# A change to a kernel

A Trainium2 kernel in raw Bass. Each change is traced through the code before it is run; then its result is given, and at the end why.

## The inputs

From the reference program:

~~~python
kernel_name = 'mk_seq_postln_d1_jaxref_r4_95c1f3'
~~~

The reference program's inputs, by name, type and shape:

~~~text
L0_attn_x: float32 [8, 1024, 256]
L0_attn_w_q: float32 [256, 256]
L0_attn_s_q: float32 []
L0_attn_b_q: float32 [256]
L0_attn_w_k: float32 [256, 256]
L0_attn_s_k: float32 []
L0_attn_b_k: float32 [256]
L0_attn_w_v: float32 [256, 256]
L0_attn_s_v: float32 []
L0_attn_b_v: float32 [256]
L0_attn_w_o: float32 [256, 256]
L0_attn_s_o: float32 []
L0_attn_b_o: float32 [256]
L0_ffn_w_gate: float32 [704, 256]
L0_ffn_w_up: float32 [704, 256]
L0_ffn_w_down: float32 [256, 704]
~~~

## The kernel

This version passes the check below. Parts that the changes do not touch are left out, as marked.

~~~python
import itertools
import math
from contextlib import ExitStack
from dataclasses import dataclass
from typing import Callable
import concourse.bass as bass
from concourse import mybir
F32 = mybir.dt.float32
F32R = mybir.dt.float32r
BF16 = mybir.dt.bfloat16
ALU = mybir.AluOpType
ACT = mybir.ActivationFunctionType
AX = mybir.AxisListType
P = 128
BANK = 512
NB, S, H = 8, 1024, 256
T = NB * S
NH, D = 16, 16
I = 704
BLK = 16
HC = H // P
GH = 4
NG = NH // GH
AV = 32
GP = GH // 2
HALF = P // 2
PARTS_Q = (0, 0, 1)
PARTS_K = (0, 1, 0)
SLOTS = len(PARTS_Q)
DV = D + 1
NTILES = T // P
KR = SLOTS * D
KM = KR + 2
SCORE_ORDER = (1, 3, 0, 2)
ALONE_ORDER = (1, 0, 3, 2)
# ... lines 36 to 41 stand in the diff
SB = 16
MU = GH * (S // P)
AHEAD = 6
LEAD = 2 * AHEAD
BQ = 32
ARRIVED = 16 * 2 * (P // BQ)
# ... lines 48 to 64 left out
class At:
    def __init__(self, r, k, unroll):
        self.r, self.k, self.u = r, k, unroll
    def plus(self, d):
        return At(self.r, self.k + d, self.u)
    def lin(self, a, c=0):
        return a * self.k + c if self.r is None else self.r * (a * self.u) + (a * self.k + c)
    def slot(self, n):
        return self.k % n
    def turn(self, n, a, c=0):
        if self.r is None:
            return a * (self.k // n) + c
        return self.r * (a * (self.u // n)) + (a * (self.k // n) + c)
    def ok(self, n):
        return self.r is not None or 0 <= self.k < n
# ... lines 80 to 88 left out
def wait(eng, sem, n):
    if isinstance(n, int):
        if n > 0:
            eng.wait_ge(sem, n)
    else:
        assert n.min_val > 0
        eng.wait_ge(sem, n)
class Chain:
    def __init__(self, eng, sem, per_step, i):
        self.eng, self.sem, self.n, self.per, self.i = eng, sem, 0, per_step, i
# ... lines 99 to 106 left out
def max_column(u):
    half, pair, t = max_tile_at(u)
    return (half * GP + pair) * (S // P) + t
class MaximaOut:
    def __init__(self, turned_rows, mrow, turned, parted, arrived):
        self.turned_rows, self.mrow, self.turned, self.parted, self.arrived = turned_rows, mrow, turned, parted, arrived
    def turn(self, nc, dve, negmax, i):
        wait(dve, self.parted, i.lin(2))
        nc.vector.transpose(self.turned_rows[:, :], negmax[:, i.slot(RING)]).then_inc(self.turned, 1)
    def part(self, nc, pool, i):
        pool.wait_ge(self.turned, i.lin(1, 1))
        wait(pool, self.arrived, i.lin(ARRIVED))
# ... lines 119 to 122 left out
    def into_stack(self, sp, qs, i):
        sp.wait_ge(self.parted, i.lin(2, 2))
        for part in range(2):
            rows = qs[KR + part:P:HALF, i.slot(RING)].bitcast(F32).rearrange("a j (t b q) -> a (j t) b q", b=P // BQ,
                                                                             q=BQ)
            for b in range(P // BQ):
                sp.dma_start(rows[:, :, b, :], self.mrow[b * BQ:(b + 1) * BQ, part].bitcast(F32)
                             ).then_inc(self.arrived, 16)
def build(nc, x, w_q, s_q, b_q, w_k, s_k, b_k, w_v, s_v, b_v, w_o, s_o, b_o, w_gate, w_up, w_down, out):
    x_tok = x.rearrange("b s h -> (b s) h")
    out_tok = out.rearrange("b s h -> (b s) h")
# ... lines 134 to 139 stand in the diff
        local = lambda inner: lambda name, shape, dt=F32: inner.enter_context(nc.sbuf_tensor(name, shape, dt))
        ps = ctx.enter_context(nc.psum_tensor("ps", [P, 8, BANK], F32))
        ident = sb("ident", [P, P])
        wT = sb("wT", [P, 2, HC, H])
        s_all = sb("s_all", [P, 4])
        b_col = sb("b_col", [P, 2, HC])
        b_row = sb("b_row", [P, 2, H])
        amax_w = sb("amax_w", [P, 3, 8 * H // BLK])
        rcp_w = sb("rcp_w", [P, 3, 8 * H // BLK])
        numbers = sb("numbers", [P, 4])
        qs = sb("qs", [P, RING, GP, S], F32R)
        ks = sb("ks", [P, RING, GP, S], F32R)
# ... lines 152 to 155 left out
        craw = sb("craw", [P, QH, BANK])
        sums = sb("sums", [GH * SB, QH, BANK // SB])
        maxima_out = MaximaOut(turned_rows, mrow, sem("mrow_turned"), sem("mrow_parted"), sem("mrow_in"))
        qk_stored = [sem(f"qk_stored{j}") for j in range(2)]
        craw_ready = sem("craw_ready")
# ... lines 161 to 168 stand in the diff
        ffn_w_in = [sem(f"ffn_w_in{j}") for j in range(3)]
        qk_float = sem("qk_float")
        v_ready = sem("v_ready")
        wt_psum = sem("wt_psum")
        wt_ready = sem("wt_ready")
        wt_split = sem("wt_split")
        scales_done = sem("scales_done")
        with ExitStack() as inner:
            sbi = local(inner)
            vals = sbi("vals", [P, NTILES, NH, DV])
            first = project(nc, sbi, sem, x_tok, (w_q, w_k, w_v, w_o), (s_q, s_k, s_v, s_o), (b_q, b_k, b_v, b_o),
# ... lines 180 to 187 stand in the diff
        room = sb("room", [P, PR * GH * BANK])
        fq = sb("fq", [P, 3 * 4 * H])
        wd = sb("wd", [P, HC, I])
# ... lines 191 to 202 stand in the diff
            def _(sp):
                first.sync(sp)
                second.sync(sp)
                third.sync(sp, range(TILES_RUN))
# ... lines 207 to 226 left out
def project(nc, sb, sem, x_tok, ws, ss, bs, ffn_ws, amax_w, rcp_w, scales_done, qk_dram, vals, ps, ident, wT, s_all, b_col, b_row, numbers, weights_in,
            qk_consts_in, vo_consts_in, qs, ks, stack_in, negmax, maxima_out, qk_stored, qk_float, v_ready):
    C = BANK
    NCH = T // C
    TJ = C // P
# ... lines 232 to 235 left out
    MX, QK, VV = 2, 4, 6
# ... lines 237 to 240 left out
    xin = sb("xin", [P, 2, TJ, H])
# ... lines 242 to 255 left out
    x_in = [sem(f"x_in{j}") for j in range(2)]
# ... lines 257 to 274 left out
    def unit_at(u):
        group, n = divmod(u, MU)
# ... lines 277 to 284 left out
        return (At(None, k, 2) for k in range(NCH))
    def load_chunk(eng, i):
        eng.dma_start(xin[:, i.slot(2)], x_tok[bass.ds(i.lin(C), C), :].rearrange("(j p) h -> p j h", p=P)
                      ).then_inc(x_in[i.slot(2)], 16)
    def sync(sp):
# ... lines 290 to 306 left out
        def stage_weights(job):
            if job is None:
                return
            wait(sp, scales_done, 3 * job)
            src = (ffn_ws[2].rearrange("(c p) i -> p c i", p=P) if job == 2
                   else ffn_ws[job].rearrange("(j p) h -> p j h", p=I // 8))
            dst = staged(job).rearrange("p (c i) -> p c i", c=src.shape[1])
            sp.dma_start(dst, src).then_inc(stage_in, 16)
        for i in chunks():
# ... lines 316 to 319 left out
            for m in range(4):
                sp.wait_ge(qk_split, i.lin(4, m + 1))
                half = qk_dram[m // 2].rearrange("t b (c p) n -> b c p t n", p=P)
                half = half[bass.ds(i.turn(2, 1), 1), m % 2, :, :, i.slot(2) * C:(i.slot(2) + 1) * C]
                sp.dma_start(half.rearrange("b p t n -> (b p) t n"),
                             parts[:, i.slot(2), m].bitcast(F32)).then_inc(qk_stored[i.slot(2)], 16)
    def gpsimd(pool):
# ... lines 327 to 334 left out
        for m in range(2, 4):
            pool.dma_start(s_all[:, m:m + 1], ss[m].partition_broadcast(P)).then_inc(vo_consts_in, 16)
            pool.dma_start(b_row[:, m - 2], bs[m].partition_broadcast(P)).then_inc(vo_consts_in, 16)
        pool.wait_ge(ident_ready, 1)
        nc.gpsimd.memset(vals[:, 0:LAST, :, D:DV], 1.0).then_inc(v_ones, 1)
        for n, value in enumerate((EPS, -0.5, 1e-12, FLAT)):
            nc.gpsimd.memset(numbers[:, n:n + 1], value).then_inc(numbers_ready, 1)
        pool.wait_ge(v_ones, 1)
        pool.wait_ge(numbers_ready, 4)
        for half in range(2):
# ... lines 345 to 348 left out
        nc.gpsimd.memset(vals[:, LAST:, :, D:DV], 1.0).then_inc(v_ones, 1)
        maxima_out.part(nc, pool, At(None, 0, RING))
    def tensor(pe):
        def weights_by_input(m):
# ... lines 353 to 355 left out
            for c in range(HC):
                for o in range(HC):
                    last = nc.tensor.transpose(ps[:, w_bank(m), c * H + o * P:c * H + (o + 1) * P],
                                               w_nat[:, m, o, c * P:(c + 1) * P], ident[:, :])
            last.then_inc(wT_psum, 1)
        def transpose_x(i):
            pe.wait_ge(x_in[i.slot(2)], i.turn(2, 16, 16))
            wait(pe, xT_ready, i.lin(1))
            for c in range(HC):
                for j in range(TJ):
                    last = nc.tensor.transpose(ps[:, c, j * P:(j + 1) * P],
                                               xin[:, i.slot(2), j, c * P:(c + 1) * P], ident[:, :])
            last.then_inc(xT_psum, 1)
        def max_unit(i, k):
# ... lines 370 to 372 left out
            group, t, pair, bank = unit_at(u)
            if u % MU == 0:
                pe.wait_ge(stack_in[group], LOADS)
            wait(pe, max_read, u)
            for half in range(2):
                rows = slice(half * HALF, half * HALF + KR)
                last = nc.tensor.matmul(ps[:, MX + half, :], qs[rows, group, pair, t * P:(t + 1) * P],
                                        ks[rows, group, pair, bank * BANK:(bank + 1) * BANK],
                                        start=True, stop=True)
            last.then_inc(max_psum, 1)
        def queries_and_keys(i, m):
            wait(pe, qk_float, i.lin(4, m - 1))
            for n, (a, b) in enumerate(PROJECTED):
# ... lines 386 to 388 left out
                for c in range(HC):
                    last = nc.tensor.matmul(ps[:, QK + m % 2, :], wqk[:, a, m // 2, c, (m % 2) * P:(m % 2 + 1) * P],
                                            x_half[:, i.slot(2), c, :], start=n == 0 and c == 0,
                                            stop=n == len(PROJECTED) - 1 and c == HC - 1)
            last.then_inc(qk_psum, 1)
        def values(i, j):
            if j % 2 == 0:
                wait(pe, v_ready, i.lin(2, j // 2 - 1))
            for c in range(HC):
                last = nc.tensor.matmul(ps[:, VV + j // 2, (j % 2) * H:(j % 2 + 1) * H],
                                        xT[:, i.slot(2), c, j * P:(j + 1) * P], wT[:, 0, c, :],
                                        start=c == 0, stop=c == HC - 1)
            if j % 2 == 1:
                last.then_inc(v_psum, 1)
# ... lines 403 to 439 left out
    def scalar(act):
        def copy_xT(i):
# ... lines 442 to 444 left out
            wait(act, v_psum, i.lin(2, -2))
            nc.scalar.activation(xh[:, i.slot(2)], ps[:, 0:2, :], ACT.Copy).then_inc(xh_ready, 1)
            nc.scalar.activation(xT[:, i.slot(2)], ps[:, 0:2, :], ACT.Copy).then_inc(xT_ready, 1)
        def copy_weights(m):
            act.wait_ge(wT_psum, m + 1)
            dst = wqk[:, 0, m] if m < 2 else wT[:, m - 2]
            nc.scalar.activation(dst, ps[:, w_bank(m), :].rearrange("p (c o) -> p c o", c=HC),
                                 ACT.Copy).then_inc(wT_ready, 1)
        def copy_qk(i, m):
            act.wait_ge(qk_psum, i.lin(4, m + 1))
            wait(act, qk_split, i.lin(4, m - 1))
# ... lines 456 to 465 left out
        for i in chunks():
# ... lines 467 to 470 left out
            wait(act, qk_stored[i.slot(2)], i.turn(2, 64))
# ... lines 472 to 480 left out
    def vector(dve):
        def take_max(i, k):
            u = units(i)[k]
            if u is not None:
                group, t, pair, bank = unit_at(u)
# ... lines 486 to 489 left out
        def whole_max(group, tiles, done):
            whole, first, second = (a.rearrange("p (h t) -> p h t", t=S // P)[:, :, 0:tiles]
                                    for a in (negmax[:, group], halfmax[:, group, 0], halfmax[:, group, 1]))
            dve.wait_ge(max_read, done)
# ... lines 494 to 507 left out
        def weight_scales(job):
# ... lines 509 to 516 left out
            nc.vector.tensor_scalar(amax_w[0:np_, job, 0:nb], amax_w[0:np_, job, 0:nb], 1.0 / 6.0, 1e-12,
                                    ALU.mult, ALU.max).then_inc(scales_done, 1)
            dve.wait_ge(scales_done, 3 * job + 2)
            nc.vector.reciprocal(rcp_w[0:np_, job, 0:nb], amax_w[0:np_, job, 0:nb]).then_inc(scales_done, 1)
        def values(i, n):
            dve.wait_ge(v_psum, i.lin(2, n + 1))
            for j in (2 * n, 2 * n + 1):
                last = nc.vector.scalar_tensor_tensor(
# ... lines 525 to 528 left out
            last.then_inc(v_ready, 1)
# ... lines 530 to 559 left out
def ffn_weight_jobs(wgu, wd):
    np_ = wgu.shape[0]
    return [(wgu[:, 0].rearrange("p j (n e) -> p (j n) e", e=BLK), np_, 8 * H // BLK),
            (wgu[:, 1].rearrange("p j (n e) -> p (j n) e", e=BLK), np_, 8 * H // BLK),
            (wd[:, :, :].rearrange("p c (n e) -> p (c n) e", e=BLK), P, HC * I // BLK)]
def invert_sums(nc, dve, i, sums, craw_stored, rden_ready):
    for qh in range(QH):
        dve.wait_ge(craw_stored[qh], i.lin(32, 32))
    nc.vector.reciprocal(sums[:, :, :], sums[:, :, :]).then_inc(rden_ready, 1)
def store_rden(sp, i, rden_dram, sums, rden_ready, rden_stored):
    sp.wait_ge(rden_ready, i.lin(1, 1))
    n = i.lin(1)
# ... lines 572 to 589 stand in the diff
    part = (PARTS_Q, PARTS_K)[side][j]
    for half in range(2):
        src = groups[part, bass.ds(i.lin(1), 1), half].rearrange("x d j n -> (x d) j n")
        at = half * HALF + j * D
        eng.dma_start(stack[at:at + D, n].bitcast(F32), src).then_inc(stack_in[n], 16)
def load_stacks(eng, i, qk_dram, qs, ks, stack_in):
    for side, stack in enumerate((qs, ks)):
        for j in range(len(PARTS_Q)):
# ... lines 598 to 604 stand in the diff
    SRING = 3
    MX, SC, PV = 0, 4, 7
    WB = I // 8
    FQ_PER_GROUP = 8
    FQ_STEPS = 6 * (2 * len(MIDS) + 5)
    prob = room[:, :].rearrange("p (r h n) -> p r h n", r=PR, h=GH)
    wgu = sb("wgu", [WB, 2, 8, H])
    max_psum = sem("max_psum")
    max_read = sem("max_read")
    score_psum = sem("score_psum")
# ... lines 615 to 620 stand in the diff
        eng.wait_ge(v_ready, 2 * (T // BANK))
    BARE = (NGR - 1) * ST - AHEAD
    BARE_BANKS = (0, 2, 3, 4)
    WT = 5
    PIECES = 2
    FILL_PE = {(NGR - 1) * ST + 2: (1, 0), (NGR - 1) * ST + 3: (1, 1),
               (NGR - 1) * ST + 6: (2, 0), (NGR - 1) * ST + 7: (2, 1)}
    FILL_ACT = {(NGR - 1) * ST + 6: (1, 1), (NGR - 1) * ST + 8: (2, 2), (NGR - 1) * ST + 11: (2, 1)}
    def number(i, s):
        return i.k * ST + s
# ... lines 631 to 648 left out
        return (At(None, k, RING) for k in range(-1, NGR))
    def maxima(i, s):
        if s < ST - AHEAD:
            return i.plus(1), 2 * (s + AHEAD)
        return i.plus(2), 2 * (s - (ST - AHEAD))
    def sync(sp):
        projections_done(sp)
        def store(i, qh):
            sp.wait_ge(craw_ready, i.lin(QH, qh + 1))
            n = i.lin(1)
            sp.dma_start(ctx_dram[bass.ds(n % NG, 1), :, bass.ds((n // NG) * S + qh * BANK, BANK)]
                         .rearrange("a p n -> (a p) n"), craw[:, qh]).then_inc(craw_stored[qh], 16)
            if qh == 0:
# ... lines 662 to 667 stand in the diff
                load_stacks(sp, i.plus(2), qk_dram, qs, ks, stack_in)
            if i.k == 0:
                for j in range(2):
                    sp.dma_start(wgu[:, j], ffn_ws[j].rearrange("(j p) h -> p j h", p=WB)).then_inc(ffn_w_in[j], 16)
# ... lines 672 to 689 stand in the diff
        def max_due(i, u):
            if u == 0:
                pe.wait_ge(stack_in[i.slot(RING)], i.turn(RING, LOADS, LOADS))
            wait(pe, max_read, item[i.k, u] - 1)
        def max_bank(i, u, bank):
            half, pair, t = max_tile_at(u)
            rows = slice(half * HALF, half * HALF + KR)
            return nc.tensor.matmul(ps[:, MX + 2 * (item[i.k, u] % 2) + bank, :],
                                    qs[rows, i.slot(RING), pair, t * P:(t + 1) * P],
                                    ks[rows, i.slot(RING), pair, bank * BANK:(bank + 1) * BANK],
                                    start=True, stop=True)
        def score_tile(i, s, n):
# ... lines 702 to 704 left out
            wait(pe, prob_ready, i.lin(ST * GH, scores_due(i, s, n)))
# ... lines 706 to 710 left out
            qh, kt = divmod(s, KT)
            pair, half = divmod(score_order(i, s)[n], 2)
# ... lines 713 to 717 left out
        def max_and_scores(j, u, ahead, first):
            if j is not None:
                max_due(j, u)
            for bank in range(QH):
                if j is not None:
                    last = max_bank(j, u, bank)
                    if bank == QH - 1:
                        last.then_inc(max_psum, 1)
                if ahead is not None:
                    score_tile(*ahead, first + bank)
        def values(i, s, half):
            qh, kt = divmod(s, KT)
            cols = slice(half * BANK // 2, (half + 1) * BANK // 2)
            if half == 0:
                pe.wait_ge(prob_ready, i.lin(ST * GH, (s + 1) * GH))
                if kt == 0:
                    wait(pe, craw_ready, i.lin(QH, qh))
                if i.k == 0 and s == 0:
                    pe.wait_ge(v_ready, 2 * (T // BANK))
            for h in range(GH):
                last = nc.tensor.matmul(ps[h * AV:h * AV + DV, PV, cols],
# ... lines 739 to 741 left out
            if half == 1:
                last.then_inc(pv_done, 1)
        def weights_across(n):
# ... lines 745 to 750 left out
            if piece == 0:
                wait(pe, wt_split, u)
            for j in range(4 * piece, 4 * piece + 4):
                last = nc.tensor.transpose(ps[:, WT + j // 4, (j % 4) * WB:(j % 4 + 1) * WB],
                                           wgu[:, m, j, c * P:(c + 1) * P], ident[0:WB, 0:WB])
            if piece == PIECES - 1:
                last.then_inc(wt_psum, 1)
# ... lines 758 to 782 left out
        for half in range(2):
            values(At(None, NGR - 1, RING), ST - 1, half)
    def scalar(act):
        def exps(i, s, tiles):
            wait(act, pv_done, i.lin(ST, s - (PR - 1)))
            for n in tiles:
                act.wait_ge(score_psum, i.lin(ST * GH, s * GH + n + 1))
                nc.scalar.activation(prob[:, prob_slot(i, s), score_order(i, s)[n], :],
                                     ps[:, score_bank(i, s, n), :],
                                     ACT.Exp, scale=float(D) ** -0.5).then_inc(prob_ready, 1)
        def copy_values(i, qh):
            act.wait_ge(pv_done, i.lin(ST, (qh + 1) * KT))
            wait(act, craw_stored[qh], i.lin(32))
            nc.scalar.activation(craw[:, qh], ps[:, PV, :], ACT.Copy).then_inc(craw_ready, 1)
        for i in groups():
            for s in range(ST):
                j, t = (i.plus(1), 0) if s == ST - 1 else (i, s + 1)
                before, qh = (i, s // KT - 1) if s else (i.plus(-1), QH - 1)
# ... lines 801 to 812 left out
    def vector(dve):
        def weights_across(u):
            m, c = divmod(u, HC)
            dve.wait_ge(wt_psum, u + 1)
# ... lines 817 to 819 left out
            nc.vector.tensor_copy(high, across).then_inc(wt_ready, 1)
            dve.wait_ge(wt_ready, u + 1)
            nc.vector.tensor_tensor(low, across, high.bitcast(F32), ALU.subtract).then_inc(wt_split, 1)
        for i in groups():
            if i.k < 0:
                continue
            for s in range(ST):
# ... lines 827 to 832 left out
                for u in (first, first + 1):
# ... lines 834 to 839 left out
                    if s == ST - AHEAD and u == 0 and i.ok(NGR - 1):
                        dve.wait_ge(max_read, item[i.k + 1, MU - 1] + 1)
                        maxima_out.turn(nc, dve, negmax, i.plus(1))
        fill.vector(dve, range(FILL))
    def gpsimd(pool):
        n = [0]
        group = [1]
        def link(ins):
            n[0] += 1
            ins.then_inc(fq_chain, 1)
# ... lines 850 to 858 stand in the diff
        for job in range(3):
            pool.wait_ge(ffn_w_in[job], 16)
        for job, half in itertools.product(range(3), range(2)):
            w, np_, nb = ffn_weight_jobs(wgu, wd)[job]
            nb = nb // 2
            blocks = slice(half * nb, (half + 1) * nb)
            w = w[:, blocks]
            norm, mag, tmp = (f[0:np_, 0:nb * BLK].rearrange("p (n e) -> p n e", e=BLK) for f in fq)
            rcp = rcp_w[0:np_, job, blocks].unsqueeze(2).to_broadcast([np_, nb, BLK])
            scale = amax_w[0:np_, job, blocks].unsqueeze(2).to_broadcast([np_, nb, BLK])
            link(nc.gpsimd.tensor_tensor(norm, w, rcp, ALU.mult))
            link(nc.gpsimd.tensor_scalar(w, norm, 0.0, 2.0, ALU.is_gt, ALU.mult))
            link(nc.gpsimd.tensor_tensor(norm, norm, norm, ALU.mult))
            for m, (mid, gain) in enumerate(MIDS):
                dst = mag if m == 0 else tmp
                link(nc.gpsimd.tensor_scalar(dst, norm, mid * mid, gain, ALU.is_gt, ALU.mult))
                if m:
                    link(nc.gpsimd.tensor_tensor(mag, mag, tmp, ALU.add))
            link(nc.gpsimd.tensor_tensor(w, w, mag, ALU.mult))
            link(nc.gpsimd.tensor_tensor(w, w, mag, ALU.subtract))
            link(nc.gpsimd.tensor_tensor(w, w, scale, ALU.mult))
        assert n[0] == FQ_STEPS
        while group[0] < NGR:
            next_maxima()
    return Programs(sync, gpsimd, tensor, scalar, vector)
# ... lines 884 to 891 stand in the diff
    centre = sb("centre", [P, 2, 2])
    bend_of_x = sb("bend_of_x", [P, H])
    bend_of_h = sb("bend_of_h", [P, I])
    xm = sb("xm", [P, H], BF16)
    xqT = sb("xqT", [P, 2, HC, P], F32R)
    blocks = sb("blocks", [P, 2, 3, NBH + NBX])
    hm = sb("hm", [P, 2, I], BF16)
    hg = sb("hg", [P, I])
# ... lines 900 to 915 stand in the diff
            at = taken[0]
            taken[0] = at + math.prod(shape)
            part = room[:, at:taken[0]]
# ... lines 919 to 925 stand in the diff
    x1 = take(U, H)
    xn = take(H)
    xg = take(H)
    xq = take(H)
    take = takes(room)
    sg = take(I)
# ... lines 932 to 938 stand in the diff
    sems = {name: sem(name) for name in names}
    stored = [sem(f"stored{j}") for j in range(2)]
    x_across = ps[:, HT + 1, H:2 * H]
    def due(eng, name, n):
        wait(eng, sems[name], min(n, NT) if isinstance(n, int) else n)
# ... lines 944 to 964 stand in the diff
                sp.dma_start(out_tok[bass.ds(t.lin(P), P), :], fin[:, t.slot(2)]
                             ).then_inc(stored[t.slot(2)], 16)
        for j in range(2):
            sp.wait_ge(stored[j], 16 * (NT // 2))
    def part_of(t, c):
        return slice(0, P) if c < IC - 1 else slice(t.slot(2) * HALF, (t.slot(2) + 1) * HALF)
    def across(t, c):
        if c < IC - 1:
            return slice(0, P), slice(c * P, (c + 1) * P)
# ... lines 974 to 984 stand in the diff
        def gate_and_up(t):
            due(pe, "xqT_ready", t.lin(1, 1))
            due(pe, "h_made", t.lin(1))
            for n0 in range(0, 2 * I, BANK):
                n1 = min(n0 + BANK, 2 * I)
                for n, (a, b) in enumerate(PRODUCTS):
                    for c in range(HC):
                        last = nc.tensor.matmul(ps[:, GU + n0 // BANK, 0:n1 - n0], xqT[:, a, c, :],
                                                wguT[:, b, c, n0:n1], start=n == 0 and c == 0,
                                                stop=n == len(PRODUCTS) - 1 and c == HC - 1)
                if n0 < I <= n1:
                    last.then_inc(sems["gate_psum"], 1)
            last.then_inc(sems["up_psum"], 1)
        def h_by_width(t):
            due(pe, "hq_ready", t.lin(1, 1))
            for c in (4, 5, 0, 1, 2, 3):
                rows, columns = across(t, c)
                last = nc.tensor.transpose(ps[rows, HT + c // 4, (c % 4) * P:(c % 4 + 1) * P],
                                           hq[:, columns], ident[:, :])
                if c in (3, IC - 1):
                    last.then_inc(sems["hT_psum"], 1)
        def wd_across(n):
            pe.wait_ge(wt_ready, 2 * HC + n)
            for c in (2 * n, 2 * n + 1):
                for tile in range(1 if c < IC - 1 else 2):
                    rows, columns = across(At(None, tile, U), c)
                    if tile == 1:
                        pe.wait_ge(craw_ready, QH * NGR)
                    for o in range(HC):
                        last = nc.tensor.transpose(
                            ps[rows, DN[tile], (c % 2) * H + o * P:(c % 2) * H + (o + 1) * P],
                            wd[:, o, columns], ident[:, :])
            last.then_inc(wt_psum, 1)
        def down(t):
            due(pe, "z_used", t.lin(1, -1))
            if t.k == 0:
                pe.wait_ge(wt_ready, 2 * HC + IC // 2)
            for c in (4, 0, 1, 2, 3):
                if c in (4, 0):
                    pe.wait_ge(sems["hT_ready"], t.lin(2, 1 if c == 4 else 2))
                last = nc.tensor.matmul(ps[:, DN[t.slot(2)], 0:H], hT[:, c, :], wdT[:, c, :],
                                        start=c == 4, stop=False)
            last.then_inc(sems["dn_read"], 1)
# ... lines 1028 to 1033 left out
        def x1_by_width(t):
            due(pe, "xq_ready", t.lin(1, 1))
            due(pe, "xqT_ready", t.lin(1))
            wait(pe, sems["hT_ready"], min(t.lin(2, 1 - 2 * 3), 2 * NT))
            for c in range(HC):
                last = nc.tensor.transpose(x_across[:, c * P:(c + 1) * P], xq[:, c * P:(c + 1) * P],
                                           ident[:, :])
            last.then_inc(sems["xt_psum"], 1)
        for i in each(ks):
            order = ((3, x1_by_width), (1, output_projection), (6, down), (3, gate_and_up), (5, h_by_width))
            if i.k == FILL:
                pe.wait_ge(wt_split, 2 * HC)
# ... lines 1046 to 1051 left out
    def scalar(act, ks, lags=range(9)):
# ... lines 1053 to 1057 left out
        def output(t):
            due(act, "rstd2_ready", t.lin(1, 1))
            shift(t, 1, "shift2_chain")
            wait(act, stored[t.slot(2)], t.turn(2, 16))
            nc.scalar.activation(fin[:, t.slot(2)], z[:, t.slot(2)], ACT.Identity, bias=centre[:, 1, 1:2],
                                 scale=rstd[:, 1, 1:2]).then_inc(sems["fin_ready"], 1)
        def x1_normal(t):
# ... lines 1065 to 1067 left out
            nc.scalar.activation(x1[:, t.slot(U)], y[:, :], ACT.Identity, bias=centre[:, 0, 1:2],
                                 scale=rstd[:, 0, 1:2]).then_inc(sems["x1_ready"], 1)
# ... lines 1070 to 1086 left out
        def bend_x(t):
# ... lines 1088 to 1092 left out
            nc.scalar.activation(xm[:, :], bend_of_x[:, :], ACT.Identity,
                                 bias=numbers[:, 3:4]).then_inc(sems["xm_ready"], 1)
        def bend_h(t):
# ... lines 1096 to 1101 left out
            nc.scalar.activation(hm[:, n], bend_of_h[:, :], ACT.Identity,
                                 bias=numbers[:, 3:4]).then_inc(sems["hm_ready"], 1)
        def copy_wd(n):
            act.wait_ge(wt_psum, 2 * HC + n + 1)
            whole = min(2, IC - 1 - 2 * n)
            last = nc.scalar.activation(wdT[:, 2 * n:2 * n + whole, :],
                                        ps[:, DN[0], 0:whole * H].rearrange("p (c o) -> p c o", o=H), ACT.Copy)
            for tile in range(0 if whole == 2 else 2):
                rows = part_of(At(None, tile, U), IC - 1)
                last = nc.scalar.activation(wdT[rows, IC - 1, :], ps[rows, DN[tile], H:2 * H], ACT.Copy)
            last.then_inc(wt_ready, 1)
# ... lines 1113 to 1124 left out
    def vector(dve, ks):
# ... lines 1126 to 1137 left out
        class Grid:
# ... lines 1139 to 1150 left out
            def add(self, bent):
                due(dve, bent, self.t.lin(1, 1))
                return nc.vector.tensor_tensor(self.norm, self.norm, self.magic, ALU.add)
        for i in each(ks):
            if i.k == RDEN_IN:
                invert_sums(nc, dve, At(None, NGR - 1, U), sums, craw_stored, rden_ready)
            t1, t2, t3, t4, t7 = (i.plus(-lag) for lag in (1, 2, 3, 4, 7))
# ... lines 1158 to 1169 left out
            if on3:
                due(dve, "xqT_high", t3.lin(1, 1))
                nc.vector.tensor_tensor(xqT[:, 1].rearrange("p c n -> p (c n)"), x_across,
                                        xqT[:, 0].rearrange("p c n -> p (c n)").bitcast(F32),
                                        ALU.subtract).then_inc(sems["xqT_ready"], 1)
            if on2 or on4:
                which = slice(0 if on4 else NBH, NBH + NBX if on2 else NBH)
                tops, scales, inverses = (blocks[:, i.slot(2), n, which] for n in range(3))
                scale(tops, scales)
                invert(scales, inverses)
            if on2:
                gx.divide().then_inc(sems["xn_ready"], 1)
            if on4:
# ... lines 1183 to 1192 stand in the diff
            if on2:
                gx.add("xm_ready").then_inc(sems["xsum_ready"], 1)
            if on1:
                due(dve, "stats1_ready", t1.lin(1, 1))
                due(dve, "rstd1_ready", t1.lin(1))
                nc.vector.bn_aggr(mv[:, 0], stats[:, 0]).then_inc(sems["mv1_ready"], 1)
            if on2:
                due(dve, "xsum_ready", t2.lin(1, 1))
                due(dve, "xq_ready", t2.lin(1))
                nc.vector.tensor_tensor(xg[:, :], xn[:, :], xm[:, :],
                                        ALU.subtract).then_inc(sems["xgrid_ready"], 1)
            if on7:
                due(dve, "dn_psum", t7.lin(1, 1))
                due(dve, "fin_ready", t7.lin(1, -1))
                nc.vector.tensor_tensor(z[:, t7.slot(2)], ps[:, DN[t7.slot(2)], 0:H], x1[:, t7.slot(U)],
                                        ALU.add).then_inc(sems["z_used"], 1)
            if on4:
                gh.add("hm_ready").then_inc(sems["hsum_ready"], 1)
            if on7:
                due(dve, "z_used", t7.lin(1, 1))
                nc.vector.bn_stats(stats[:, 1], z[:, t7.slot(2)]).then_inc(sems["stats2_ready"], 1)
            if on3:
# ... lines 1215 to 1217 left out
                nc.vector.tensor_tensor(h[:, :], sg[:, :], up, ALU.mult).then_inc(sems["h_made"], 1)
            if on7:
                due(dve, "stats2_ready", t7.lin(1, 1))
                due(dve, "fin_ready", t7.lin(1))
                nc.vector.bn_aggr(mv[:, 1], stats[:, 1]).then_inc(sems["mv2_ready"], 1)
    def gpsimd(pool, ks):
        def power(t, n, chain, name):
            link = Chain(pool, sems[chain], 1, t)
            link(nc.gpsimd.tensor_tensor(rstd[:, n, 0:1], mv[:, n, 1:2], numbers[:, 0:1], ALU.add))
            nc.gpsimd.tensor_tensor(rstd[:, n, 1:2], rstd[:, n, 0:1], numbers[:, 1:2],
# ... lines 1228 to 1246 stand in the diff
                due(pool, "x1_ready", t.lin(1))
                power(t, 0, "pow1_chain", "rstd1_ready")
            t = i.plus(-2)
            if t.ok(NT):
                due(pool, "xgrid_ready", t.lin(1, 1))
                due(pool, "xt_psum", t.lin(1))
                nc.gpsimd.tensor_tensor(xq[:, :].rearrange("p (n e) -> p n e", e=BLK),
                                        xg[:, :].rearrange("p (n e) -> p n e", e=BLK),
                                        xs[:, t.slot(2), 1].unsqueeze(2).to_broadcast([P, NBX, BLK]),
                                        ALU.mult).then_inc(sems["xq_ready"], 1)
            t = i.plus(-4)
            if t.ok(NT):
# ... lines 1259 to 1262 left out
                wait(pool, sems["hT_psum"], t.lin(2))
                nc.gpsimd.tensor_tensor(hq[:, :].rearrange("p (n e) -> p n e", e=BLK),
                                        hg[:, :].rearrange("p (n e) -> p n e", e=BLK),
                                        hs[:, t.slot(2), 1].unsqueeze(2).to_broadcast([P, NBH, BLK]),
                                        ALU.mult).then_inc(sems["hq_ready"], 1)
# ... lines 1268 to 1292 left out
~~~

## The check

Each version is built for the chip and then run in the instruction-level simulator with its race detector on. The run must end, and the outputs must be finite and agree with the reference within bounds. A version can fail by a data race, a semaphore race, a deadlock, NaN or inf, wrong values, a read of memory that it has not written, or a refusal by the build. The simulator fills memory that was never written with NaN and refuses most reads of bytes that still belong to an earlier tile. The race detector takes semaphore waits and drains, with what follows from them, as order. Queue order serves between TensorE's matmuls and transposes, except in the row-tile case below; on another engine it does not order a compute instruction's write after an earlier compute instruction's read, whatever the distance. It also counts as data races, when nothing orders them, two engines on one PSUM bank and 32-partition quadrant, reads included; two matmuls from different row tiles of one tiling mode into one bank and quadrant; and two Pool instructions in which different Q7 cores both read or both write the same 16 partitions, the cores being counted from each operand's start partition. A wait on an engine's compute instruction covers its earlier compute instructions. Most reads of SBUF or PSUM bytes last written under another tensor's name are refused, padding included.

## Change 1, to the kernel above

~~~diff
--- before.py
+++ after.py
@@ -36,6 +36,7 @@
 RING = 3
 PR = 3
 PAIRS = 3
+READY = (NB - 1) * S // P // 2
 LOADS = 16 * 4 * SLOTS
 NGR = NB * NG
 QH = S // BANK
@@ -134,6 +135,7 @@
     qk_dram = nc.dram_tensor("qk_parts", [2, 2, NB, H, S], F32, kind="Internal").ap()
     ctx_dram = nc.dram_tensor("ctx_raw", [NG, P, T], F32, kind="Internal").ap()
     rden_dram = nc.dram_tensor("rden", [NH, T], F32, kind="Internal").ap()
+    ready_dram = nc.dram_tensor("ready", [READY, P, 2 * HC * 2 * P], F32, kind="Internal").ap()
     with ExitStack() as ctx:
         sb = lambda name, shape, dt=F32: ctx.enter_context(nc.sbuf_tensor(name, shape, dt))
         sem = lambda name: ctx.enter_context(nc.semaphore(name))
@@ -161,8 +163,8 @@
         craw_stored = [sem(f"craw_stored{j}") for j in range(QH)]
         rden_ready = sem("rden_ready")
         rden_stored = sem("rden_stored")
-        c_in = [sem(f"c_in{j}") for j in range(PAIRS)]
-        x_in = [sem(f"x3_in{j}") for j in range(PAIRS)]
+        pair_in = [sem(f"pair_in{j}") for j in range(PAIRS)]
+        passing_stored = sem("passing_stored")
         weights_in = [sem(f"weights_in{j}") for j in range(4)]
         qk_consts_in = [sem(f"qk_consts_in{j}") for j in range(2)]
         vo_consts_in = sem("vo_consts_in")
@@ -180,8 +182,7 @@
                             (w_gate, w_up, w_down), amax_w, rcp_w, scales_done, qk_dram, vals, ps, ident, wT, s_all, b_col, b_row, numbers, weights_in, qk_consts_in,
                             vo_consts_in, qs, ks, stack_in, negmax, maxima_out, qk_stored, qk_float,
                             v_ready)
-        cin = sb("cin", [P, PAIRS, 2, HC, 2 * P])
-        xin = sb("xin3", [P, PAIRS, 2, H])
+        pairs = sb("pairs", [P, PAIRS, 3, HC, 2 * P])
         wguT = sb("wguT", [P, 2, HC, 2 * I], F32R)
         wdT = sb("wdT", [P, (I + P - 1) // P, H])
         buffers = feed_buffers(sb)
@@ -191,12 +192,12 @@
         spare = sb("spare", [P, 1])
         third = feed(nc, sem, room, fq, buffers, x_tok, ctx_dram, rden_dram, out_tok, ps, ident, wT, s_all, b_row,
                      wguT, wd, wdT, wt_psum, wt_ready, wt_split, numbers, sums, craw_ready, craw_stored, rden_ready, rden_stored,
-                     cin, xin, c_in, x_in)
+                     ready_dram, pairs, pair_in, passing_stored)
         with ExitStack() as inner:
             second = attend(nc, local(inner), sem, room, qk_dram, vals, ctx_dram, rden_dram, ps, ident,
                             (w_gate, w_up, w_down), amax_w, rcp_w, scales_done, ffn_w_in, wguT, wdT, qs, ks, stack_in,
                             negmax, maxima_out, qk_stored, qk_float, v_ready, wt_ready, wt_split, craw, sums,
-                            craw_ready, craw_stored, rden_ready, rden_stored, x_tok, cin, xin, c_in, x_in,
+                            craw_ready, craw_stored, rden_ready, rden_stored, x_tok, ready_dram, pairs, pair_in, passing_stored, b_row,
                             [fq[:, j * 4 * H:(j + 1) * 4 * H] for j in range(3)], wd, wt_psum, numbers, spare, third)
         with nc.Block() as block:
             @block.sync
@@ -572,18 +573,20 @@
     for qh in range(QH):
         dst = rden_dram[bass.ds((n % NG) * GH, GH), bass.ds((n // NG) * S + qh * BANK, BANK)]
         sp.dma_start(dst.rearrange("h (s n) -> h s n", s=SB), sums[:, qh]).then_inc(rden_stored, 16)
-def load_context(sp, i, ctx_dram, rden_dram, cin, c_in):
-    n = (i.k // 2) % PAIRS
+def load_raw(sp, p, x_tok, ctx_dram, rden_dram, dst, loaded):
     raw = ctx_dram.rearrange("(c g) (h a) t -> c (g h) a t", c=HC, a=AV)[:, :, 0:D, :]
     rden = rden_dram.rearrange("(c h) t -> c h t", c=HC)
+    tokens = bass.ds(p * 2 * P, 2 * P)
     for c in range(HC):
-        sp.dma_start(cin[:, n, 0, c], raw[c, :, :, bass.ds(i.lin(P), 2 * P)]).then_inc(c_in[n], 16)
-        sp.dma_start(cin[:, n, 1, c], rden[c, :, bass.ds(i.lin(P), 2 * P)].unsqueeze(1)
-                     .to_broadcast([NH // HC, D, 2 * P])).then_inc(c_in[n], 16)
-def load_x(sp, i, x_tok, xin, x_in):
-    n = (i.k // 2) % PAIRS
-    sp.dma_start(xin[:, n], x_tok[bass.ds(i.lin(P), 2 * P), :].rearrange("(j p) h -> p j h", p=P)
-                 ).then_inc(x_in[n], 16)
+        sp.dma_start(dst[:, 0, c], raw[c, :, :, tokens]).then_inc(loaded, 16)
+        sp.dma_start(dst[:, 2, c], rden[c, :, tokens].unsqueeze(1).to_broadcast([NH // HC, D, 2 * P])
+                     ).then_inc(loaded, 16)
+    sp.dma_start(dst[:, 1], x_tok[tokens, :].rearrange("(j p) h -> p j h", p=P)).then_inc(loaded, 16)
+def load_ready(sp, p, ready_dram, pairs, pair_in):
+    sp.dma_start(pairs[:, p % PAIRS, 0:2], ready_dram[p].rearrange("p (a c n) -> p a c n", a=2, c=HC)
+                 ).then_inc(pair_in[p % PAIRS], 16)
+def pair_loads(p):
+    return sum(16 if q < READY else 80 for q in range(p % PAIRS, p + 1, PAIRS))
 def load_stack(eng, i, side, j, qk_dram, stack, stack_in):
     n = i.slot(RING)
     groups = qk_dram[side].rearrange("t b (g j a d) n -> t (b g) a d j n", d=D, a=2, j=GP)
@@ -598,7 +601,7 @@
             load_stack(eng, i, side, j, qk_dram, stack, stack_in)
 def attend(nc, sb, sem, room, qk_dram, vals, ctx_dram, rden_dram, ps, ident, ffn_ws, amax_w, rcp_w,
            scales_done, ffn_w_in, wguT, wdT, qs, ks, stack_in, negmax, maxima_out, qk_stored, qk_float, v_ready, wt_ready, wt_split, craw, sums,
-           craw_ready, craw_stored, rden_ready, rden_stored, x_tok, cin, xin, c_in, x_in, fq, wd,
+           craw_ready, craw_stored, rden_ready, rden_stored, x_tok, ready_dram, pairs, pair_in, passing_stored, b_row, fq, wd,
            wt_psum, numbers, spare, fill):
     KT = S // P
     ST = QH * KT
@@ -615,6 +618,9 @@
     prob_ready = sem("prob_ready")
     pv_done = sem("pv_done")
     fq_chain = sem("fq_chain")
+    passing = sb("passing", [P, 3, HC, 2 * P])
+    passing_in = sem("passing_in")
+    passing_ready = sem("passing_ready")
     def projections_done(eng):
         for j in range(2):
             eng.wait_ge(qk_stored[j], 64 * (T // BANK // 2))
@@ -662,6 +668,17 @@
                 wait(sp, rden_stored, i.lin(16 * QH))
             sp.dma_start(sums[:, qh], craw[D:P:AV, qh, :].rearrange("h (s n) -> h s n", s=SB)
                          ).then_inc(craw_stored[qh], 16)
+        def load_passing(p):
+            done = (p // (NG) + 1) * NG
+            for qh in range(QH):
+                sp.wait_ge(craw_stored[qh], 32 * done)
+            sp.wait_ge(rden_stored, 16 * QH * done)
+            wait(sp, passing_stored, 16 * p)
+            load_raw(sp, p, x_tok, ctx_dram, rden_dram, passing, passing_in)
+        def store_passing(p):
+            sp.wait_ge(passing_ready, 2 * (p + 1))
+            sp.dma_start(ready_dram[p].rearrange("p (a c n) -> p a c n", a=2, c=HC), passing[:, 0:2]
+                         ).then_inc(passing_stored, 16)
         for i in groups():
             if i.ok(NGR - 2):
                 wait(sp, pv_done, i.lin(ST))
@@ -672,18 +689,18 @@
                 sp.dma_start(wd[:, :, :], ffn_ws[2].rearrange("(c p) i -> p c i", p=P)).then_inc(ffn_w_in[2], 16)
             if i.plus(-1).ok(NGR):
                 store_rden(sp, i.plus(-1), rden_dram, sums, rden_ready, rden_stored)
+            if i.plus(-NG - 1).ok(READY):
+                store_passing(i.k - NG - 1)
             if i.ok(NGR):
                 store(i, 0)
+            if i.plus(-NG).ok(READY):
+                load_passing(i.k - NG)
             if i.ok(NGR - 1):
                 maxima_out.into_stack(sp, qs, i.plus(1))
             if i.k == NGR - 3:
-                for qh in range(QH):
-                    sp.wait_ge(craw_stored[qh], 32 * (NGR - NG))
-                sp.wait_ge(rden_stored, 16 * QH * (NGR - NG))
-                sp.wait_ge(pv_done, ST * (NGR - NG))
-                for n in range(0, 2 * PAIRS, 2):
-                    load_context(sp, At(None, n, 2), ctx_dram, rden_dram, cin, c_in)
-                    load_x(sp, At(None, n, 2), x_tok, xin, x_in)
+                sp.wait_ge(passing_stored, 16 * PAIRS)
+                for p in range(PAIRS):
+                    load_ready(sp, p, ready_dram, pairs, pair_in)
             if i.ok(NGR):
                 store(i, 1)
     def tensor(pe):
@@ -850,9 +867,18 @@
             pool.wait_ge(fq_chain, n[0])
             if n[0] % FQ_PER_GROUP == 0:
                 next_maxima()
+        def pass_pair(p):
+            pool.wait_ge(passing_in, 80 * (p + 1))
+            nc.gpsimd.tensor_tensor(passing[:, 0], passing[:, 0], passing[:, 2],
+                                    ALU.mult).then_inc(passing_ready, 1)
+            for j in range(2):
+                last = nc.gpsimd.tensor_tensor(passing[:, 1, j], passing[:, 1, j], b_row[:, 1], ALU.add)
+            last.then_inc(passing_ready, 1)
         def next_maxima():
             maxima_out.part(nc, pool, At(None, group[0], RING))
             group[0] += 1
+            if 0 <= group[0] - 2 - NG < READY:
+                pass_pair(group[0] - 2 - NG)
         next_maxima()
         projections_done(pool)
         pool.wait_ge(scales_done, 9)
@@ -884,8 +910,6 @@
 def feed_buffers(sb):
     IC = (I + P - 1) // P
     NBX, NBH = H // BLK, I // BLK
-    xb = sb("xb", [P, 2, H])
-    ctxT = sb("ctxT", [P, 2, HC, P])
     stats = sb("stats", [P, 2, 6])
     mv = sb("mv", [P, 2, 2])
     rstd = sb("rstd", [P, 2, 2])
@@ -900,16 +924,17 @@
     hq = sb("hq", [P, I])
     hT = sb("hT", [P, IC, P])
     fin = sb("fin", [P, 2, H])
-    return xb, ctxT, stats, mv, rstd, centre, bend_of_x, bend_of_h, xm, xqT, blocks, hm, hg, hq, hT, fin
+    return stats, mv, rstd, centre, bend_of_x, bend_of_h, xm, xqT, blocks, hm, hg, hq, hT, fin
 def feed(nc, sem, room, first_room, buffers, x_tok, ctx_dram, rden_dram, out_tok, ps, ident, wT, s_all, b_row, wguT, wd, wdT,
-         wt_psum, wt_ready, wt_split, numbers, sums, craw_ready, craw_stored, rden_ready, rden_stored, cin, xin, c_in, x_in):
+         wt_psum, wt_ready, wt_split, numbers, sums, craw_ready, craw_stored, rden_ready, rden_stored,
+         ready_dram, pairs, pair_in, passing_stored):
     NT = T // P
     IC = (I + P - 1) // P
     DN, WO, HT, GU = (0, 7), 1, 2, 4
     U = 7
     NBX, NBH = H // BLK, I // BLK
     RDEN_IN, RDEN_OUT = 6, 8
-    RDEN_DUE = NT - S // P - 2 * PAIRS
+    RAW = 2 * READY
     def takes(room):
         taken = [0]
         def take(*shape):
@@ -919,7 +944,7 @@
             return part if len(shape) == 1 else part.rearrange("p (a b) -> p a b", a=shape[0])
         return take
     take = takes(first_room)
-    (xb, ctxT, stats, mv, rstd, centre, bend_of_x, bend_of_h, xm, xqT, blocks, hm, hg, hq, hT, fin) = buffers
+    (stats, mv, rstd, centre, bend_of_x, bend_of_h, xm, xqT, blocks, hm, hg, hq, hT, fin) = buffers
     hs, xs = blocks[:, :, :, 0:NBH], blocks[:, :, :, NBH:NBH + NBX]
     grids = [0]
     y = take(H)
@@ -932,7 +957,7 @@
     h = take(I)
     hn = take(2, I)
     z = take(2, H)
-    names = ("xb_ready ctxT_ready wo_psum wo_used mv1_ready rstd1_ready "
+    names = ("xb_ready ctx_ready wo_psum wo_used mv1_ready rstd1_ready "
              "x1_ready xsum_ready xgrid_ready xq_ready xt_psum xqT_high xqT_ready xn_ready xm_ready xbend_ready hn_ready hm_ready hbend_ready gate_psum up_psum silu_ready h_made "
              "hsum_ready hgrid_ready hq_ready hT_psum hT_ready dn_read dn_psum z_used mv2_ready rstd2_ready fin_ready "
              "stats1_ready stats2_ready grid_chain pow1_chain pow2_chain shift1_chain shift2_chain").split()
@@ -944,21 +969,27 @@
     def each(ks):
         return (At(None, k, U) for k in ks)
     def sync(sp, ks):
-        def load(i):
-            due(sp, "ctxT_ready", i.lin(1, 2 - 2 * PAIRS))
-            load_context(sp, i, ctx_dram, rden_dram, cin, c_in)
-            due(sp, "xb_ready", i.lin(1, 2 - 2 * PAIRS))
-            load_x(sp, i, x_tok, xin, x_in)
+        def load(t):
+            p = t.k // 2
+            due(sp, "wo_used", t.lin(1, 2 - 2 * PAIRS))
+            if p < READY:
+                if p == PAIRS:
+                    sp.wait_ge(passing_stored, 16 * (READY - 1))
+                if p == READY - 1:
+                    sp.wait_ge(passing_stored, 16 * READY)
+                load_ready(sp, p, ready_dram, pairs, pair_in)
+            else:
+                if p == READY:
+                    for qh in range(QH):
+                        sp.wait_ge(craw_stored[qh], 32 * NGR)
+                    sp.wait_ge(rden_stored, 16 * QH * NGR)
+                load_raw(sp, p, x_tok, ctx_dram, rden_dram, pairs[:, p % PAIRS], pair_in[p % PAIRS])
         for i in each(ks):
             if i.k == RDEN_OUT:
                 store_rden(sp, At(None, NGR - 1, U), rden_dram, sums, rden_ready, rden_stored)
             t = i.plus(2 * (PAIRS - 1))
             if i.k % 2 == 0 and i.k > 0 and t.ok(NT):
                 load(t)
-            if i.k == RDEN_DUE:
-                for qh in range(QH):
-                    sp.wait_ge(craw_stored[qh], 32 * NGR)
-                sp.wait_ge(rden_stored, 16 * QH * NGR)
             t = i.plus(-8)
             if t.ok(NT):
                 due(sp, "fin_ready", t.lin(1, 1))
@@ -974,11 +1005,15 @@
         return slice(0, part_of(t, c).stop), slice(I - part_of(t, c).stop, I)
     def tensor(pe, ks, cs=range(HC)):
         def output_projection(t):
+            pair, half = t.k // 2, t.k % 2
             if 0 in cs:
-                due(pe, "ctxT_ready", t.lin(1, 1))
+                if t.k < RAW:
+                    pe.wait_ge(pair_in[pair % PAIRS], pair_loads(pair))
+                else:
+                    pe.wait_ge(sems["ctx_ready"], t.k - RAW + 1)
                 due(pe, "wo_used", t.lin(1))
             for c in cs:
-                last = nc.tensor.matmul(ps[:, WO, 0:H], ctxT[:, t.slot(2), c, :], wT[:, 1, c, :],
+                last = nc.tensor.matmul(ps[:, WO, 0:H], pairs[:, pair % PAIRS, 0, c, half * P:(half + 1) * P], wT[:, 1, c, :],
                                         start=c == 0, stop=c == HC - 1)
             if HC - 1 in cs:
                 last.then_inc(sems["wo_psum"], 1)
@@ -1183,10 +1218,14 @@
                 gh.divide().then_inc(sems["hn_ready"], 1)
             if on1:
                 due(dve, "wo_psum", t1.lin(1, 1))
-                due(dve, "xb_ready", t1.lin(1, 1))
+                pair, half = t1.k // 2, t1.k % 2
+                if t1.k < RAW:
+                    dve.wait_ge(pair_in[pair % PAIRS], pair_loads(pair))
+                else:
+                    dve.wait_ge(sems["xb_ready"], t1.k - RAW + 1)
                 due(dve, "x1_ready", t1.lin(1))
                 nc.vector.scalar_tensor_tensor(out=y[:, :], in0=ps[:, WO, 0:H], scalar=s_all[:, 3:4],
-                                               in1=xb[:, t1.slot(2)], op0=ALU.mult,
+                                               in1=pairs[:, pair % PAIRS, 1, half], op0=ALU.mult,
                                                op1=ALU.add).then_inc(sems["wo_used"], 1)
                 due(dve, "wo_used", t1.lin(1, 1))
                 nc.vector.bn_stats(stats[:, 0], y[:, :]).then_inc(sems["stats1_ready"], 1)
@@ -1228,19 +1267,13 @@
                                     ALU.pow).then_inc(sems[name], 1)
             link.close()
         for i in each(ks):
-            if i.ok(NT):
-                n = i.slot(2)
-                pair, half = (i.k // 2) % PAIRS, i.k % 2
-                pool.wait_ge(c_in[pair], i.turn(2 * PAIRS, 32 * HC, 32 * HC))
-                due(pool, "wo_psum", i.lin(1, -1))
-                raw, rcp = (cin[:, pair, part, :, half * P:(half + 1) * P] for part in range(2))
-                nc.gpsimd.tensor_tensor(ctxT[:, n], raw, rcp,
-                                        ALU.mult).then_inc(sems["ctxT_ready"], 1)
-            if i.ok(NT):
-                pool.wait_ge(x_in[pair], i.turn(2 * PAIRS, 16, 16))
-                due(pool, "wo_used", i.lin(1, -1))
-                nc.gpsimd.tensor_tensor(xb[:, i.slot(2)], xin[:, pair, half], b_row[:, 1],
-                                        ALU.add).then_inc(sems["xb_ready"], 1)
+            if RAW <= i.k < NT:
+                pair, half = i.k // 2, i.k % 2
+                pool.wait_ge(pair_in[pair % PAIRS], pair_loads(pair))
+                raw, rcp = (pairs[:, pair % PAIRS, part, :, half * P:(half + 1) * P] for part in (0, 2))
+                nc.gpsimd.tensor_tensor(raw, raw, rcp, ALU.mult).then_inc(sems["ctx_ready"], 1)
+                with_b = pairs[:, pair % PAIRS, 1, half]
+                nc.gpsimd.tensor_tensor(with_b, with_b, b_row[:, 1], ALU.add).then_inc(sems["xb_ready"], 1)
             t = i.plus(-1)
             if t.ok(NT):
                 due(pool, "mv1_ready", t.lin(1, 1))
~~~

### Trace

1. The hunks in order.
 - Constant `READY = (NB - 1) * S // P // 2` = 7168 // 128 // 2 = 28.
 - DRAM tensor `ready` of shape [28, 128, 1024].
 - Semaphores `c_in` and `x3_in` become `pair_in[3]`, and `passing_stored` is new.
 - SBUF `cin` and `xin3` become `pairs` [128, 3, 3, 2, 256].
 - `load_raw`, `load_ready` and `pair_loads` replace the two loaders.
 - `attend` gains `passing` and two semaphores, plus `load_passing` and `store_passing` on SP and `pass_pair` on Pool. The preload at k = 29 changes.
 - `feed_buffers` drops `xb` and `ctxT`.
 - In `feed`: SP loads, PE `output_projection`, the DVE `y` step and the Pool head of the loop all work on `pairs`.

2. Shapes of the loaders. `dst[:, 0, c]` is [128, 256], and `raw[c, :, :, tokens]` is 8 x 16 x 256, which matches. The x load puts [128, 2, 256] into `dst[:, 1]`, which matches because HC = 2 and 2P = H = 256. That makes 2 + 2 + 1 = 5 DMAs, or 80 counts, as `pair_loads` and `80 * (p + 1)` say. `ready_dram[p]` has 2·2·256 = 1024 elements per partition. The shapes close.

3. `pair_in` counts. Slot 1 holds pairs 1, 4, ..., 25 (nine loads, 144), then 28 (224), then 31 (304). Can a reload overlap a reader? `load(t)` at i.k = 2 has t.k = 6, p = 3, and waits `wo_used` >= 6 + 2 - 6 = 2. So DVE has read both halves of pair 0, and PE's read came before that through `wo_psum`. It closes.

4. `passing` on SP for a middle trip, k = 10. `store_passing(5)` waits `passing_ready` >= 12. `load_passing(6)` waits `craw_stored` >= 32·8 = 256, `rden_stored` >= 256 and `passing_stored` >= 96. Groups 0 to 7 were stored by k = 8, and store 5 has just been issued. Pool's `pass_pair(6)` runs after `part` of group 11, whose `into_stack` follows `load_passing(6)` in SP's own order. No cycle appears here.

5. Operands of `pass_pair`. They are SBUF only, fp32, all 128 partitions, updated in place, so each Q7 core stays on its own 16 partitions. The first call needs `group[0]` = 6, after `projections_done(pool)`; that function's printed tail waits `v_ready`. The DMA wait for `b_row` is in left-out lines. The multiply and the adds touch different parts of `passing`, and the last add's increment covers the earlier one. It closes on the printed lines.

6. Last trips. `groups()` appears to end with `range(-1, NGR)`, so k stops at 31. At k = 31 `load_passing(27)` is issued (31 - 4 = 27 < 28), while `store_passing` reaches only 31 - 5 = 26. On Pool, `while group[0] < NGR` ends with `group[0]` = 32, and the last call is `pass_pair(26)`. Is pair 27 handled elsewhere? Both functions are local to `attend`, and the diff shows no other call. In `feed`, p = 27 meets `sp.wait_ge(passing_stored, 16 * READY)` = 448, against 27·16 = 432. SP would stop there for ever, since no other instruction increments `passing_stored`. That is a hang, but in `feed`, at i.k = 50.

7. SBUF layout. `vals = sbi("vals", [P, NTILES, NH, DV])` is the first tensor of the inner stack, 64·16·17·4 = 69632 bytes. That stack closes before `pairs` is allocated, yet `attend` takes `vals` and PE reads it. So `pairs` and what follows lie over `vals`, which is safe only while the writers come late. Summing what precedes `room`, after the change:
 - `pairs` 18432, `wguT` 22528, `wdT` 6144: 47104.
 - `feed_buffers`: stats 48, mv, rstd and centre 16 each, bend_of_x 1024, bend_of_h 2816, xm 512, xqT 2048, blocks 1440, hm 2816, hg 2816, hq 2816, hT 3072, fin 2048: 21504.
 - Total 68608.
 Before the change `cin` + `xin3` were also 18432, but `xb` and `ctxT` added 4096, giving 72704. `room` therefore began above the 69632 bytes of `vals`; now it begins 1024 bytes inside it. Padding the five odd-sized buffers to 32, 128 or even 256 bytes adds less than 1024.

8. Does the overlap matter? `prob` is `room`, and slot 0, head 0 covers its first 2048 bytes. `nc.scalar.activation(prob[:, prob_slot(i, s), ...], ..., ACT.Exp, ...)` writes them from the first group on. The 1024 overlapped bytes belong to `vals` token tile 63, at 63·1088 = 68544 to 69632, so everything in that tile after its first 64 bytes (128 with padding) is hit. Tile 63 is read by batch 7, groups 28 to 31, at kt = 7. For group 28, heads 0 to 3 take bytes 0 to 271 of the tile, and heads 2 and 3 are overwritten under any of these paddings. The PE operand is then last written under the name `room`, and the check refuses such a read. Could the writer be late enough? No: `prob` is in use through all 32 groups.

9. The same spot for ordering. Taking prob slots as step mod 3, the read is global step 28·16 + 7 = 455, and step 456 writes slot 0 after a `pv_done` wait that asks only for 454. An unordered write beside the same read is possible too, but the stale contents need no particular timing.

10. The other overlay. The preload at k = 29 lost its explicit `pv_done` wait. `pairs` covers `vals` tiles 0 to 16, batches 0 to 2. The iteration's own `wait(sp, pv_done, i.lin(ST))` gives 29·16 = 464 steps, past those batches, so that removal closes. `passing` lies beyond `room`, `fq` and `wd`, clear of `vals`.

11. The raw tail in `feed`. For tiles 56 to 63 Pool waits the full `pair_loads`, works in place and increments `ctx_ready` and `xb_ready`. PE and DVE wait t.k - 55. Each half is a separate column range, so PE's reading of half 0 does not meet Pool's write of half 1. It closes.

12. Weighing. Two faults stand. The missing pass and store of pair 27 would hang SP deep in `feed`. Earlier, in group 28 of `attend`, PE should read `vals` tile 63 from bytes that `room` has held since group 0, because dropping `xb` and `ctxT` moved `room` down by 4096 bytes over a margin of 3072 bytes, unpadded. That rests on stacked allocation, which the existing reuse of the space of `vals` suggests. The forecast is a refused read, with the hang behind it.

Verdict before the run: it reads memory that it has not written, or goes out of bounds (chance of passing: 3 in 100).

### Result

The version failed with a data race.

~~~text
RaceCondition: Single-core race (core 0)
WRITE(room) without proper synchronization with prior op WRITE(vals) which is DVE instruction #201, but this WRITE is only synchronized with DVE instructions through #198.
Prior Instruction I-27495 : DVE TensorScalarPtr out=[dt.float32@vals_set+17136:[[17408, 128], [17, 16], [1, 16]]] in=[dt.float32@ps_set+3840:[[4096, 128], [1, 256]], dt.float32@s_all_set+2:[[4, 128], [1, 1]], dt.float32@b_row_set:[[512, 128], [1, 256]]] op0=AluOpType.mult reverse0=False op1=AluOpType.add reverse1=False apply_transpose=False is_tensor_scalar_addr=False is_scalar_tensor_tensor=True is_tensor_tensor_scan=False negate_second_output=False  update:S[v_ready]++1
Current Instruction I-19493 : ACT Activation wait:S[score_psum]>=3 out=[dt.float32@room_set:[[6144, 128], [1, 512]]] in=[dt.float32@ps_set+3072:[[4096, 128], [1, 512]], 0, 0.25, 0] func=ActivationFunctionType.Exp  update:S[prob_ready]++1
~~~

## Trying a fix

Steps 7 and 8 found this overlay: `vals_set+17136` is tile 63, written by DVE #201, and `room_set` is prob slot 0, whose writer knows DVE only through #198. Restoring the dropped 4096 bytes restores the layout; step 6's unserved pair 27 becomes raw.

~~~diff
--- before.py
+++ after.py
@@ -37,5 +37,5 @@
 PR = 3
 PAIRS = 3
-READY = (NB - 1) * S // P // 2
+READY = (NB - 1) * S // P // 2 - 1
 LOADS = 16 * 4 * SLOTS
 NGR = NB * NG
@@ -187,4 +187,5 @@
         wdT = sb("wdT", [P, (I + P - 1) // P, H])
         buffers = feed_buffers(sb)
+        clear_of_vals = sb("clear_of_vals", [P, 2 * BANK])
         room = sb("room", [P, PR * GH * BANK])
         fq = sb("fq", [P, 3 * 4 * H])
~~~

`room`, `fq`, `wd` and `wgu` return to their passing offsets. With `READY` 27, pair 26 is loaded at k = 30 and stored at k = 31, and `feed` takes pair 27 raw; a pass added at Pool's end could have blocked the fill. Space is the cost: printed tensors total about 202,000 bytes per partition, likely under the limit. A left-out reliance on the old `xb_ready` or `ctxT_ready` order is the remaining risk. Chance of passing: 77 in 100.

The patched version passed the check.

The run confirms that the two hunks together pass; the patched version was not run on a chip. The pad cures the overlap and costs 4096 bytes; by the unpadded count, 1024 allocated after the scope of `vals` closes and before `room` would clear `vals`. "Restores the layout" is too wide: `feed_buffers` stays 4096 lower. `READY` 27 leaves pair 27 to `feed`, not proven alone; its pass and store in `attend` are the other place. The printed tensors total 201,012 bytes, not 202,000, and those of left-out lines come on top.

## Why change 1 failed

An address shared by two tensors needs the new one's first write ordered after the old one's last write and last read. The checker takes only semaphore waits, with what follows from them, as cross-engine order, and PE's `v_ready` wait in `values` follows the first exps. Before the change, by the unpadded count, `room` began 3072 bytes past `vals`.

The results on a chip would be at risk: the Trainium skill's overview calls unsynced concurrent access to the same memory a real hazard (not run). By the unpadded count an order between the two writes alone would not save them, since `room` is written through all groups and tile 63 of `vals` is read from group 28 on.

The trace in hindsight. Steps 7 and 8 found the real overlap, and the unpadded arithmetic recounts correctly. The remarks on padding do not: padding the five buffers to 256 bytes adds exactly 1024, not less, which would end the overlap, and padding to 128 bytes adds 512, which would start `room` 576 bytes into tile 63, past heads 0 to 3, so step 8's "under any of these paddings" is false. Step 8 also took the first failure to be PE's read in group 28, "the check refuses such a read", and asked only whether the exp writer could be late. It never asked whether the write of `vals` is ordered before that exp. Step 9 compared the read with a later exp and ranked a race second. Step 12's forecast of a refused read, and the verdict, follow from that and are wrong.

The printed code showed the earlier pair. `exps` waits `pv_done`, trivially at the start, and `score_psum`; `pe.wait_ge(v_ready, 2 * (T // BANK))` stands in `values` under `if i.k == 0 and s == 0`, behind `prob_ready`. The write-write pair in group 0 comes long before group 28. That no wait in the left-out lines of PE or ACT orders it rests on the message.

The second fault, step 6's hang on `16 * READY` = 448 against 432, showed in no run. The patched version lacks it by the code: with `READY` 27, `store_passing(26)` at k = 31 is the last one needed, and 16 · 27 = 432 is reached.

To carry over. When a change removes buffers from a stack that reuses a closed scope's space, recompute where every later buffer starts, and for each new overlap test its first write against the old tensor's last write as well as its last read.
